# A change to a kernel

A Trainium2 kernel in Tile. Each change is traced through the code before it is run; then its result is given, and at the end why.

## The inputs

The reference program's inputs, by name, type and shape:

~~~text
L0_attn_x: float32 [4, 512, 1024]
L0_attn_w_qkv: float32 [1536, 1024]
L0_attn_b_qkv: float32 [1536]
L0_attn_w_o: float32 [1024, 1024]
L0_attn_b_o: float32 [1024]
L0_ffn_gate_w: float32 [8, 1024]
L0_ffn_base_w: float32 [1024, 1024]
L0_ffn_base_b: float32 [1024]
L0_ffn_lora_A: float32 [8, 16, 1024]
L0_ffn_lora_B: float32 [8, 1024, 16]
~~~

## The kernel

This version passes the check below.

~~~python
import heapq
import math
from contextlib import ExitStack
from functools import partial
import concourse.bass as bass
import concourse.tile as tile
from concourse import mybir
from concourse.masks import make_causal_mask, make_identity
from concourse._compat import with_exitstack
F32 = mybir.dt.float32
AF = mybir.ActivationFunctionType
ALU = mybir.AluOpType
AX = mybir.AxisListType
P = 128
HEADS, KV_HEADS, HD = 32, 8, 32
GROUP = HEADS // KV_HEADS
E, R = 8, 16
LORA_SCALE = 2.0
EPS = 1e-5
MASKED = -1e30
QUADS = P // HD
SIGNAL = 0.1
FILL = 0.3
TILING = 0.4
PAIRED = 0.55
SAFE = 0.6
class Task:
    def __init__(self, at=None):
        self.at, self.then = at, []
    def finish(self, at):
        self.at = at
        then, self.then = self.then, []
        for f in then:
            f()
class Slots:
    def __init__(self, n):
        self.free, self.queue = [0.0] * n, []
    def take(self):
        task = Task()
        if self.free and not self.queue:
            task.finish(heapq.heappop(self.free))
        else:
            self.queue.append(task)
        return task
    def give(self, at):
        if self.queue:
            self.queue.pop(0).finish(at)
        else:
            heapq.heappush(self.free, at)
class Op:
    def __init__(self, urgent, **on):
        self.urgent, self.on = urgent, on
        self.ready = self.seq = self.resume = None
class Step:
    def __init__(self, us, issue, needs=(), bank=False, soon=()):
        self.us, self.issue, self.needs = us, issue, list(needs) + list(soon)
        self.tiled = False
        self.bank, self.soon = bank, soon
        self.done = Task()
class Order:
    ENGINES = ("dve", "act", "pool", "sp")
    def __init__(self, banks):
        self.now = self.at = 0.0
        self.free = dict.fromkeys(self.ENGINES, 0.0)
        self.waiting = {e: [] for e in self.ENGINES}
        self.seq = 0
        self.banks = banks
    def start(self, chain, at=0.0):
        task = Task()
        self._go_on(chain, task, at)
        return task
    def _go_on(self, chain, task, at):
        outer, self.at = self.at, at
        self._goes_on(chain, task, at)
        self.at = outer
    def _goes_on(self, chain, task, at):
        what = next(chain, None)
        if what is None:
            task.finish(at)
        elif isinstance(what, Op):
            self.seq += 1
            what.ready, what.seq = at, self.seq
            what.resume = partial(self._go_on, chain, task)
            for e in what.on:
                self.waiting[e].append(what)
        elif isinstance(what, float):
            self._go_on(chain, task, at + what)
        else:
            tasks = [what] if isinstance(what, Task) else what
            left = [t for t in tasks if t.at is None]
            if not left:
                self._go_on(chain, task, max([at] + [t.at for t in tasks]))
                return
            count = [len(left)]
            def one_more():
                count[0] -= 1
                if not count[0]:
                    self._go_on(chain, task, max([at] + [t.at for t in tasks]))
            for t in left:
                t.then.append(one_more)
    def _next(self):
        best = None
        for e in self.ENGINES:
            ops = self.waiting[e]
            if not ops:
                continue
            start = max(self.free[e], min(op.ready for op in ops))
            op = min(
                (op for op in ops if op.ready <= start + 1e-9), key=lambda op: (op.urgent, op.seq)
            )
            us = op.on[e][0]
            sooner = [
                o for o in ops if o.urgent < op.urgent and o.ready < start + us / 2
            ]
            if sooner:
                op = min(sooner, key=lambda o: (o.ready, o.seq))
                start = max(self.free[e], op.ready)
            if best is None or start < best[0]:
                best = (start, e, op)
        return best
    def run(self, until):
        while True:
            what = self._next()
            if what is None or what[0] > until:
                return
            start, e, op = what
            for other in op.on:
                self.waiting[other].remove(op)
            us, issue = op.on[e]
            issue()
            self.free[e] = start + us
            op.resume(start + us + SIGNAL)
    def _ready(self, step):
        at = 0.0
        for t in step.needs:
            if t.at is None:
                return None
            at = max(at, t.at)
        if step.bank:
            if not self.banks.free:
                return None
            at = max(at, self.banks.free[0])
        return at
    def _take(self, step):
        if step.bank:
            heapq.heappop(self.banks.free)
        step.issue()
    def _choice(self, scores, values, lanes):
        later, ready = [], []
        score = scores[0] if scores else None
        pairs = (
            score is not None
            and values
            and values[0].tiled
            and all(t.at is not None for t in score.needs if t not in score.soon)
        )
        for lane in lanes:
            at = self._ready(lane[0])
            if at is None:
                continue
            later.append(at)
            if at <= self.now:
                if lane is values and pairs:
                    ready.append(lane)
                elif at + SAFE <= self.now:
                    return lane, None
                else:
                    ready.insert(0 if not ready or ready[0] is values else len(ready), lane)
        if ready:
            return ready[0], None
        what = self._next()
        if what is not None:
            later.append(max(what[0], self.now + 1e-6))
        if not later:
            raise RuntimeError("TensorE's work cannot go on")
        return None, min(later)
    def tensor(self, scores, urgent, values, dense):
        while True:
            self.run(self.now)
            dense = [lane for lane in dense if lane]
            lanes = [lane for lane in [scores, *urgent, values] if lane]
            lanes += sorted(dense, key=lambda lane: lane[0].bank)
            if not lanes:
                break
            lane, at = self._choice(scores, values, lanes)
            if lane is None:
                self.now = at
                continue
            steps = [lane.pop(0)]
            us = steps[0].us + TILING * steps[0].tiled
            if lane is scores and values and values[0].tiled:
                at = self._ready(values[0])
                if at is not None and at <= self.now:
                    steps.append(values.pop(0))
                    us = steps[0].us + steps[1].us + PAIRED
            for step in steps:
                self._take(step)
            self.now += us
            for step in steps:
                step.done.finish(self.now + FILL)
        self.run(float("inf"))
@with_exitstack
def kernel_body(
    ctx: ExitStack,
    tc: tile.TileContext,
    x: bass.AP,
    w_qkv: bass.AP,
    b_qkv: bass.AP,
    w_o: bass.AP,
    b_o: bass.AP,
    w_gl: bass.AP,
    w_base: bass.AP,
    b_base: bass.AP,
    w_lora: bass.AP,
    rope: bass.AP,
    out: bass.AP,
):
    nc = tc.nc
    NT, D = x.shape
    S = rope.shape[0]
    NQ = S // P
    ND = D // P
    NH = D // 512
    T = NT // P
    QKV = w_qkv.shape[1]
    KVD = KV_HEADS * HD
    NKT = KVD // P
    GL = E + E * R
    PSUM = bass.MemoryType.PSUM
    QSCALE = 1.0 / math.sqrt(HD)
    BANKS, SOFT = 4, 8
    const = ctx.enter_context(tc.tile_pool(name="const", bufs=1))
    xpool = ctx.enter_context(tc.tile_pool(name="xpool", bufs=1))
    acts = ctx.enter_context(tc.tile_pool(name="acts", bufs=3))
    ropes = ctx.enter_context(tc.tile_pool(name="ropes", bufs=1))
    qpool = ctx.enter_context(tc.tile_pool(name="qpool", bufs=3))
    kvpool = ctx.enter_context(tc.tile_pool(name="kvpool", bufs=3))
    soft = ctx.enter_context(tc.tile_pool(name="soft", bufs=SOFT))
    small = ctx.enter_context(tc.tile_pool(name="small", bufs=2))
    ps_sc = ctx.enter_context(tc.tile_pool(name="ps_sc", bufs=1, space=PSUM))
    ps = ctx.enter_context(tc.tile_pool(name="ps", bufs=BANKS, space=PSUM))
    ctx.enter_context(tc.manual_schedule())
    banks = Slots(BANKS)
    soft_slots, act_slots = Slots(SOFT), Slots(3)
    qT_slots, kT_slots, raw_slots, turn_slots = Slots(3), Slots(3), Slots(2), Slots(1)
    xa_slots, y_slots, w_slots = Slots(1), Slots(1), Slots(2)
    order = Order(banks)
    start = order.start
    def dve(us, urgent, issue):
        return Op(urgent, dve=(us, issue))
    def act(us, urgent, issue):
        return Op(urgent, act=(us, issue))
    def pool(us, urgent, issue):
        return Op(urgent, pool=(us, issue))
    def sp(us, issue):
        return Op(0, sp=(us, issue))
    def copy(n, out, in_):
        return Op(
            0,
            act=(0.15 + n * 0.00085, lambda: nc.scalar.copy(out(), in_())),
            dve=(0.15 + n * 0.00105, lambda: nc.vector.tensor_copy(out(), in_())),
        )
    ident = const.tile([P, P], F32, name="ident")
    make_identity(nc, ident)
    cmask = const.tile([P, P], F32, name="cmask")
    make_causal_mask(nc, cmask, MASKED)
    earlier = const.tile([P, E, E], F32, name="earlier")
    nc.gpsimd.memset(earlier, 1.0)
    nc.gpsimd.affine_select(
        out=earlier,
        in_=earlier,
        compare_op=ALU.is_gt,
        fill=0.0,
        base=0,
        pattern=[[1, E], [-1, E]],
        channel_multiplier=0,
    )
    neg_half = const.tile([P, 1], F32, name="neg_half")
    nc.gpsimd.memset(neg_half, -0.5)
    wqkv_sb = const.tile([P, ND, QKV], F32, name="wqkv_sb")
    rope_sb = const.tile([P, NQ, 2, HD], F32, name="rope_sb")
    bqkv_sb = const.tile([P, QKV], F32, name="bqkv_sb")
    wo_sb = const.tile([P, ND, D], F32, name="wo_sb")
    bo_sb = const.tile([P, D], F32, name="bo_sb")
    wgl_sb = const.tile([P, ND, GL], F32, name="wgl_sb")
    wbase_sb = const.tile([P, ND, D], F32, name="wbase_sb")
    wlora_sb = const.tile([P, D], F32, name="wlora_sb")
    bbase_sb = const.tile([P, D], F32, name="bbase_sb")
    LANDS = 2.0
    RATE = 370.0
    loaded = {}
    def load(name, kb, out, in_):
        loaded[name] = Task()
        return name, kb, out, in_
    def chunks(name, w_sb, w, at, n):
        return [
            load(
                (name, at, c),
                P * n * 4 / 1024,
                w_sb[:, c, at : at + n],
                w[c * P : (c + 1) * P, at : at + n],
            )
            for c in range(ND)
        ]
    def loads(what):
        def lands(name):
            yield LANDS
            loaded[name].finish(order.at)
        for name, kb, out, in_ in what:
            yield sp(kb / RATE, lambda: nc.sync.dma_start(out=out, in_=in_))
            start(lands(name), order.at)
    class Norm:
        def __init__(self, name, urgent):
            self.name, self.urgent = name, urgent
            self.stats = None
        def half(self, src, h):
            if self.stats is None:
                self.stats = small.tile([P, NH, 6], F32, tag="stats", name=f"stats_{self.name}")
            cols = slice(h * 512, (h + 1) * 512)
            yield dve(
                0.69,
                self.urgent,
                lambda: nc.vector.bn_stats(out=self.stats[:, h, :], in_=src()[:, cols]),
            )
        def scale(self):
            name = self.name
            def aggr():
                self.mv = small.tile([P, 2], F32, tag="mv", name=f"mv_{name}")
                nc.vector.bn_aggr(out=self.mv, in_=self.stats)
            def eps():
                self.veps = small.tile([P, 1], F32, tag="veps", name=f"veps_{name}")
                nc.vector.tensor_scalar_add(self.veps, self.mv[:, 1:2], EPS)
            def root():
                self.rstd = small.tile([P, 1], F32, tag="rstd", name=f"rstd_{name}")
                nc.gpsimd.tensor_tensor(out=self.rstd, in0=self.veps, in1=neg_half, op=ALU.pow)
            yield dve(0.2, self.urgent, aggr)
            yield dve(0.15, self.urgent, eps)
            yield pool(0.6, 0, root)
        def apply(self, dst, src, h):
            cols = slice(h * 512, (h + 1) * 512)
            yield dve(
                0.7,
                self.urgent,
                lambda: nc.vector.tensor_scalar(
                    dst()[:, cols],
                    src()[:, cols],
                    self.mv[:, 0:1],
                    self.rstd,
                    ALU.subtract,
                    ALU.mult,
                ),
            )
    def add_half(y, z, h, urgent, either=False):
        cols = slice(h * 512, (h + 1) * 512)
        def issue(engine):
            engine.tensor_tensor(out=y()[:, cols], in0=y()[:, cols], in1=z()[:, cols], op=ALU.add)
        on = {"pool": (1.3, partial(issue, nc.gpsimd))}
        if either:
            on["dve"] = (0.7, partial(issue, nc.vector))
        yield Op(urgent, **on)
    def transposes(dst, src, halves, name, slot):
        steps, ready = [], []
        for h in range(NH):
            ready.append(Task())
            def issue(h=h):
                pt = ps.tile([P, 4, P], F32, tag="ps", name=f"pt_{name}_{h}")
                for c in range(4):
                    at = (4 * h + c) * P
                    nc.tensor.transpose(pt[:, c, :], src()[:, at : at + P], ident)
                def end():
                    yield step.done
                    yield copy(512, lambda: dst()[:, 4 * h : 4 * h + 4, :], lambda: pt)
                    banks.give(order.at)
                    ready[h].finish(order.at)
                step = steps_of[h]
                start(end(), order.now)
            steps.append(Step(0.44, issue, [halves[h], slot], bank=True))
        steps_of = list(steps)
        return steps, ready
    def project(lhsT, w_sb, at, n, name, needs, take, more=None):
        acc = []
        steps = []
        def issue(c):
            if not acc:
                acc.append(ps.tile([P, 512], F32, tag="ps", name=f"acc_{name}"))
            last = c == ND - (more is None)
            nc.tensor.matmul(
                acc[0][:, :n],
                lhsT=lhsT()[:, c, :] if c < ND else more[0](),
                rhs=w_sb[:, c, at : at + n] if c < ND else more[1][:, at : at + n],
                start=(c == 0),
                stop=last,
            )
            if last:
                start(take(acc[0], steps_of[c].done), order.now)
        for c in range(ND + (more is not None)):
            us = 0.858 if n == 512 else 0.24
            steps.append(Step(us, partial(issue, c), needs[c], bank=(c == 0)))
        steps_of = list(steps)
        return steps
    def rotated(acc, b_at, n, i, name, urgent, hold):
        nh, half = n // HD, HD // 2
        yield raw_slots.take()
        raw = ropes.tile([P, 512], F32, tag="raw", bufs=2, name=f"raw_{name}")
        yield dve(
            0.1 + n * 0.00115,
            0,
            lambda: nc.vector.tensor_add(raw[:, :n], acc[:, :n], bqkv_sb[:, b_at : b_at + n]),
        )
        banks.give(order.at)
        yield turn_slots.take()
        turn = ropes.tile([P, 512], F32, tag="turn", name=f"turn_{name}")
        raw3, turn3 = (a[:, :n].rearrange("p (h d) -> p h d", d=HD) for a in (raw, turn))
        for a, b in ((0, half), (half, 0)):
            sin = rope_sb[:, i, 1, a : a + half].unsqueeze(1).to_broadcast([P, nh, half])
            yield dve(
                0.1 + n * 0.00065,
                urgent,
                lambda: nc.vector.tensor_tensor(
                    out=turn3[:, :, a : a + half],
                    in0=raw3[:, :, b : b + half],
                    in1=sin,
                    op=ALU.mult,
                ),
            )
        cos = rope_sb[:, i, 0, :].unsqueeze(1).to_broadcast([P, nh, HD])
        yield pool(
            0.2 + n * 0.0021,
            1,
            lambda: nc.gpsimd.tensor_tensor(out=raw3, in0=raw3, in1=cos, op=ALU.mult),
        )
        yield dve(
            0.1 + n * 0.0012,
            urgent,
            lambda: nc.vector.tensor_add(raw[:, :n], raw[:, :n], turn[:, :n]),
        )
        turn_slots.give(order.at)
        hold.append(raw)
    class Sequence:
        def __init__(self, b):
            self.kT = [None] * NKT
            self.kT_taken = [kT_slots.take() for _ in range(NKT)]
            self.has_k, self.v, self.has_v = {}, {}, {}
            self.b = b
            self.left = [NQ * GROUP] * NKT
        def k_tile(self, kt):
            if self.kT[kt] is None:
                self.kT[kt] = kvpool.tile([P, S], F32, tag="kT", name=f"kT_{self.b}_{kt}")
            return self.kT[kt]
    class Tokens:
        def __init__(self, t):
            self.t, self.i = t, t % NQ
            self.qT, self.has_q = {}, [Task() for _ in range(NH)]
            self.has_y, self.h_half = Task(), [Task() for _ in range(NH)]
            self.aT, self.has_aT = None, [Task() for _ in range(ND)]
            self.aT_taken, self.o_done, self.q_done = Task(), Task(), Task()
            self.low_done, self.hT_taken = Task(), Task()
            self.q_left = [GROUP] * NH
            self.seq = None
    class Job:
        def __init__(self, tok, name, has_k=True, has_q=True):
            self.tok, self.name, self.has_k, self.has_q = tok, name, has_k, has_q
            self.issued, self.in_x = Task(), [Task() for _ in range(NH)]
            self.xn = self.xnT = self.after = None
    tokens = [Tokens(t) for t in range(T)]
    first = T - NQ
    line = tokens[:first] + tokens[first + 1 :] + [tokens[first]]
    jobs = [Job(tok, f"{tok.t}", has_q=tok.t != first) for tok in tokens]
    jobs.append(Job(tokens[first], f"{first}q", has_k=False))
    for n, tok in enumerate(line):
        tok.before = line[n - 1] if n else None
        tok.last = n == T - 1
    def load_x(job):
        yield xa_slots.take()
        if job is not jobs[0]:
            yield has_wk
        rows = slice(job.tok.t * P, (job.tok.t + 1) * P)
        job.xn = xpool.tile([P, D], F32, tag="xa", name=f"xa_{job.name}")
        def lands(h):
            yield LANDS
            job.in_x[h].finish(order.at)
        for h in range(NH):
            cols = slice(h * 512, (h + 1) * 512)
            yield sp(
                P * 512 * 4 / 1024 / RATE,
                lambda: nc.sync.dma_start(out=job.xn[:, cols], in_=x[rows, cols]),
            )
            start(lands(h), order.at)
        job.issued.finish(order.at)
    def load_y(tok):
        last = tok.last
        yield (xa_slots if last else y_slots).take()
        yield has_wqkv
        def issue():
            tag = "xa" if last else "y"
            tok.y = xpool.tile([P, D], F32, tag=tag, name=f"y_{tok.t}")
            nc.sync.dma_start(out=tok.y, in_=x[tok.t * P : (tok.t + 1) * P, :])
        yield sp(P * D * 4 / 1024 / RATE, issue)
        yield LANDS
        tok.has_y.finish(order.at)
    def qkv(job, has_k, has_q):
        tok = job.tok
        t, i, seq = tok.t, tok.i, tok.seq
        norm = Norm(f"1_{job.name}", 3)
        halves = [Task() for _ in range(NH)]
        def normed():
            for h in range(NH):
                yield job.in_x[h]
                yield from norm.half(lambda: job.xn, h)
            yield from norm.scale()
            for h in range(NH):
                yield from norm.apply(lambda: job.xn, lambda: job.xn, h)
                halves[h].finish(order.at)
        start(normed())
        def xnT():
            if job.xnT is None:
                job.xnT = acts.tile([P, ND, P], F32, tag="actT", name=f"T_xn_{job.name}")
            return job.xnT
        taken = Task()
        def take_slot():
            if job.after is not None:
                yield job.after.aT_taken
            yield act_slots.take()
            taken.finish(order.at)
        start(take_slot())
        turns, ready = transposes(xnT, lambda: job.xn, halves, f"xn_{job.name}", taken)
        def free_x():
            yield [s.done for s in turns]
            xa_slots.give(order.at)
            if job is jobs[-1]:
                start(load_y(line[-1]), order.at)
        start(free_x())
        def take_kv(acc, done):
            yield done
            if not has_q:
                act_slots.give(order.at)
            has_v = seq.has_v[i]
            def v_issue():
                seq.v[i] = kvpool.tile([P, KVD], F32, tag="v", bufs=6, name=f"v_{t}")
                nc.vector.tensor_add(
                    seq.v[i], acc[:, KVD : 2 * KVD], bqkv_sb[:, D + KVD : D + 2 * KVD]
                )
            yield dve(0.41, 0, v_issue)
            has_v.finish(order.at)
            yield from rotated(acc, D, KVD, i, f"k_{t}", 2, raw_k)
            k_ready.finish(order.at)
        def turn_k():
            pt = ps.tile([P, 4, P], F32, tag="ps", name=f"pt_k_{t}")
            for kt in range(NKT):
                nc.tensor.transpose(pt[:, kt, :], raw_k[0][:, kt * P : (kt + 1) * P], ident)
            def end():
                yield step_k.done
                raw_slots.give(order.at)
                for kt in range(NKT):
                    yield copy(
                        P,
                        lambda: seq.k_tile(kt)[:, i * P : (i + 1) * P],
                        lambda: pt[:, kt, :],
                    )
                banks.give(order.at)
                seq.has_k[i].finish(order.at)
            start(end(), order.now)
        raw_k, k_ready = [], Task()
        step_k = Step(0.23, turn_k, [k_ready] + seq.kT_taken, bank=True)
        raw_q, q_ready = [[] for _ in range(NH)], [Task() for _ in range(NH)]
        def take_q(h, acc, done):
            yield done
            if h == NH - 1:
                act_slots.give(order.at)
            yield from rotated(acc, h * 512, 512, i, f"q_{t}_{h}", 2, raw_q[h])
            yield qT_slots.take()
            q_ready[h].finish(order.at)
        def turn_q(h):
            pt = ps.tile([P, 4, P], F32, tag="ps", name=f"pt_q_{t}_{h}")
            for c in range(4):
                nc.tensor.transpose(pt[:, c, :], raw_q[h][0][:, c * P : (c + 1) * P], ident)
            def end():
                yield steps_q[h].done
                raw_slots.give(order.at)
                tok.qT[h] = qpool.tile([P, 4, P], F32, tag="qT", name=f"qT_{t}_{h}")
                yield act(
                    0.6, 0, lambda: nc.scalar.activation(tok.qT[h], pt, AF.Copy, scale=QSCALE)
                )
                banks.give(order.at)
                tok.has_q[h].finish(order.at)
            start(end(), order.now)
        steps_q = [Step(0.44, partial(turn_q, h), [q_ready[h]], bank=True) for h in range(NH)]
        def needs(at, n):
            return [
                [ready[c // 4]] + ([loaded["qkv", at, c]] if not t else []) for c in range(ND)
            ]
        def take_aT():
            yield tok.has_q
            yield act_slots.take()
            tok.aT_taken.finish(order.at)
        products, turned = [], []
        if has_k:
            products += project(
                xnT, wqkv_sb, D, 2 * KVD, f"kv_{t}", needs(D, 2 * KVD), take_kv
            )
            turned.append(step_k)
        if has_q:
            for h in range(NH):
                products += project(
                    xnT,
                    wqkv_sb,
                    h * 512,
                    512,
                    f"q_{t}_{h}",
                    needs(h * 512, 512),
                    partial(take_q, h),
                )
            turned += steps_q
            start(take_aT())
        return turns, products, turned
    def attention_out(tok):
        t = tok.t
        norms = Norm(f"2_{t}", 2), Norm(f"3_{t}", 2)
        halves = [Task() for _ in range(NH)]
        summed = [Task() for _ in range(NH)]
        slot = Task()
        def w():
            if not hasattr(tok, "w"):
                tok.w = xpool.tile([P, D], F32, tag="wide", bufs=2, name=f"w_{t}")
            return tok.w
        def take_slot():
            if tok.before is not None:
                yield tok.before.o_done
            yield w_slots.take()
            slot.finish(order.at)
        start(take_slot())
        def take(h, acc, done):
            yield done
            if h == NH - 1:
                act_slots.give(order.at)
                tok.o_done.finish(order.at)
            cols = slice(h * 512, (h + 1) * 512)
            yield dve(0.69, 0, lambda: nc.vector.tensor_add(w()[:, cols], acc, bo_sb[:, cols]))
            banks.give(order.at)
            yield from norms[0].half(w, h)
            halves[h].finish(order.at)
        def sum_half(h):
            yield from norms[0].apply(w, w, h)
            yield from add_half(lambda: tok.y, w, h, 1, tok.last)
            yield from norms[1].half(lambda: tok.y, h)
            summed[h].finish(order.at)
        def rest():
            yield halves
            yield tok.has_y
            yield from norms[0].scale()
            for h in range(NH):
                start(sum_half(h), order.at)
            yield summed
            yield from norms[1].scale()
            for h in range(NH):
                yield from norms[1].apply(w, lambda: tok.y, h)
                tok.h_half[h].finish(order.at)
        start(rest())
        first = [loaded["o", 0, c] for c in range(ND)]
        steps = []
        for h in range(NH):
            needs = [
                ([tok.has_aT[ND - 2], slot] if not c else [tok.has_aT[c]])
                + ([first[c]] if not t else [])
                for c in range(ND)
            ]
            steps += project(
                lambda: tok.aT, wo_sb, h * 512, 512, f"o_{t}_{h}", needs, partial(take, h)
            )
        return steps
    def gate(t, logits_ps, w):
        lg = small.tile([P, E], F32, tag="lg", name=f"lg_{t}")
        yield dve(0.16, 2, lambda: nc.vector.tensor_copy(lg, logits_ps))
        nmax = small.tile([P, 1], F32, tag="gmax", name=f"gmax_{t}")
        yield dve(0.16, 2, lambda: nc.vector.tensor_reduce(nmax, lg, AX.X, ALU.max, negate=True))
        own = lg.unsqueeze(2).to_broadcast([P, E, E])
        other = lg.unsqueeze(1).to_broadcast([P, E, E])
        ex = small.tile([P, E], F32, tag="ex", name=f"ex_{t}")
        def exps():
            yield act(0.3, 1, lambda: nc.scalar.activation(ex, lg, AF.Exp, bias=nmax))
        has_ex = start(exps(), order.at)
        above = small.tile([P, E, E], F32, tag="above", bufs=1, name=f"above_{t}")
        tied = small.tile([P, E, E], F32, tag="tied", bufs=1, name=f"tied_{t}")
        rank = small.tile([P, E], F32, tag="rank", name=f"rank_{t}")
        for us, issue in (
            (0.3, lambda: nc.vector.tensor_tensor(out=above, in0=other, in1=own, op=ALU.is_gt)),
            (0.3, lambda: nc.vector.tensor_tensor(out=tied, in0=other, in1=own, op=ALU.is_equal)),
            (0.3, lambda: nc.vector.tensor_tensor(out=tied, in0=tied, in1=earlier, op=ALU.mult)),
            (0.3, lambda: nc.vector.tensor_tensor(out=above, in0=above, in1=tied, op=ALU.add)),
            (0.22, lambda: nc.vector.tensor_reduce(rank, above, AX.X, ALU.add)),
        ):
            yield dve(us, 2, issue)
        yield has_ex
        total = small.tile([P, 1], F32, tag="gtot", name=f"gtot_{t}")
        yield dve(
            0.25,
            2,
            lambda: nc.vector.scalar_tensor_tensor(
                w, rank, 2.0, ex, ALU.is_lt, ALU.mult, accum_out=total
            ),
        )
        yield dve(0.16, 2, lambda: nc.vector.reciprocal(total, total))
        yield dve(
            0.23,
            2,
            lambda: nc.vector.tensor_scalar(w, w, total, LORA_SCALE, ALU.mult, ALU.mult),
        )
    def ffn(tok):
        t = tok.t
        def hT():
            if not hasattr(tok, "hT"):
                tok.hT = acts.tile([P, ND, P], F32, tag="actT", name=f"T_h_{t}")
            return tok.hT
        taken = Task()
        def take_slot():
            yield tok.h_half[0]
            yield act_slots.take()
            taken.finish(order.at)
            tok.hT_taken.finish(order.at)
        start(take_slot())
        turns, ready = transposes(hT, lambda: tok.w, tok.h_half, f"h_{t}", taken)
        low_in = Task()
        def take_gl(gl, done):
            yield done
            w = small.tile([P, E], F32, tag="w", name=f"w_{t}")
            yield from gate(t, gl[:, :E], w)
            tok.low = small.tile([P, E, R], F32, tag="low", bufs=1, name=f"low_{t}")
            yield dve(
                0.29,
                2,
                lambda: nc.vector.tensor_tensor(
                    out=tok.low,
                    in0=gl[:, E:GL].rearrange("p (e r) -> p e r", r=R),
                    in1=w.unsqueeze(2).to_broadcast([P, E, R]),
                    op=ALU.mult,
                ),
            )
            banks.give(order.at)
            low_in.finish(order.at)
        def turn_low():
            pt = ps.tile([P, 4, P], F32, tag="ps", name=f"pt_low_{t}")
            nc.tensor.transpose(pt[:, 0, :], tok.low.rearrange("p e r -> p (e r)"), ident)
            def end():
                yield step_low.done
                tok.lowT = small.tile([P, P], F32, tag="lowT", bufs=1, name=f"lowT_{t}")
                yield copy(P, lambda: tok.lowT, lambda: pt[:, 0, :])
                banks.give(order.at)
                tok.low_done.finish(order.at)
            start(end(), order.now)
        step_low = Step(0.11, turn_low, [low_in], bank=True)
        norm = Norm(f"4_{t}", 3)
        halves = [Task() for _ in range(NH)]
        added, out_halves = [Task() for _ in range(NH)], [Task() for _ in range(NH)]
        def take(n, acc, done):
            yield done
            cols = slice(n * 512, (n + 1) * 512)
            yield dve(
                0.69, 0, lambda: nc.vector.tensor_add(tok.w[:, cols], acc, bbase_sb[:, cols])
            )
            banks.give(order.at)
            yield from norm.half(lambda: tok.w, n)
            halves[n].finish(order.at)
        def out_half(h):
            yield from norm.apply(lambda: tok.w, lambda: tok.w, h)
            yield from add_half(lambda: tok.y, lambda: tok.w, h, 2, tok.last)
            added[h].finish(order.at)
            cols = slice(h * 512, (h + 1) * 512)
            yield sp(
                0.7,
                lambda: nc.sync.dma_start(
                    out=out[t * P : (t + 1) * P, cols], in_=tok.y[:, cols]
                ),
            )
            yield LANDS
            out_halves[h].finish(order.at)
        def rest():
            yield halves
            act_slots.give(order.at)
            yield from norm.scale()
            for h in range(NH):
                start(out_half(h), order.at)
            yield added
            w_slots.give(order.at)
            yield out_halves
            if not tok.last:
                y_slots.give(order.at)
        start(rest())
        def needs(name, at, more=()):
            return [
                [ready[c // 4]] + ([loaded[name, at, c]] if not t else []) for c in range(ND)
            ] + list(more)
        gl = project(
            hT,
            wgl_sb,
            0,
            GL,
            f"gl_{t}",
            [[r, loaded["gl"]] if not t else [r] for r in (ready[c // 4] for c in range(ND))],
            take_gl,
        )
        f = [
            project(
                hT,
                wbase_sb,
                n * 512,
                512,
                f"f_{t}_{n}",
                needs("base", 0, [[tok.low_done] + ([loaded["lora"]] if not t else [])]),
                partial(take, n),
                more=(lambda: tok.lowT, wlora_sb),
            )
            for n in range(NH)
        ]
        return turns, gl + f[0][:ND] + f[1][:2] + f[0][ND:] + f[1][2:], [step_low]
    class Group:
        def __init__(self, tok, at, n):
            self.tok, self.seq, self.at, self.n = tok, tok.seq, at, n
            self.kt = at // GROUP
            self.name = f"{tok.t}_{at}"
            self.parts = 2 if self.tok in line[-2:] else 1
            self.exps, self.normed = [Task() for _ in range(QUADS)], [Task() for _ in range(QUADS)]
            self.pr, self.prT = [None] * QUADS, [None] * QUADS
            self.has_prT = [Task() for _ in range(QUADS)]
    def scores(g):
        tok, seq = g.tok, g.seq
        i, n = tok.i, (tok.i + 1) * P
        sc = ps_sc.tile([P, QUADS, 512], F32, tag="sc", name=f"sc_{g.name}")
        for c in range(g.n):
            for r in range(QUADS):
                rows = slice(r * HD, (r + 1) * HD)
                nc.tensor.matmul(
                    sc[:, r, c * n : (c + 1) * n],
                    lhsT=tok.qT[g.kt][rows, (g.at + c) % GROUP, :],
                    rhs=seq.kT[g.kt][rows, :n],
                    start=True,
                    stop=True,
                )
        sc4 = sc[:, :, : g.n * n].rearrange("p r (c k) -> p r c k", c=g.n)
        nmax = small.tile([P, QUADS, GROUP], F32, tag="nmax", name=f"nmax_{g.name}")
        total = small.tile([P, QUADS, GROUP], F32, tag="total", name=f"total_{g.name}")
        rtot = small.tile([P, QUADS, GROUP], F32, tag="rtot", name=f"rtot_{g.name}")
        def quadrant(r):
            yield soft_slots.take()
            pr = soft.tile([P, GROUP, P], F32, tag="soft", name=f"pr_{g.name}_{r}")
            pr = g.pr[r] = pr.rearrange("p a b -> p (a b)")
            for c in range(g.n):
                yield act(
                    0.42 + n * 0.00092,
                    1,
                    lambda: nc.scalar.activation(
                        pr[:, c * n : (c + 1) * n],
                        sc4[:, r, c, :],
                        AF.Exp,
                        bias=nmax[:, r, c : c + 1],
                        accum_out=total[:, r, c : c + 1],
                    ),
                )
            g.exps[r].finish(order.at)
            yield dve(0.17, 1, lambda: nc.vector.reciprocal(rtot[:, r, : g.n], total[:, r, : g.n]))
            for c in range(g.n):
                yield pool(
                    0.3 + n * 0.00085,
                    1,
                    lambda: nc.gpsimd.tensor_scalar(
                        pr[:, c * n : (c + 1) * n],
                        pr[:, c * n : (c + 1) * n],
                        rtot[:, r, c : c + 1],
                        1.0,
                        ALU.mult,
                        ALU.mult,
                    ),
                )
            g.normed[r].finish(order.at)
        def softmax():
            yield g.scored.done
            tok.q_left[g.kt] -= g.n
            if not tok.q_left[g.kt]:
                qT_slots.give(order.at)
            seq.left[g.kt] -= g.n
            if not seq.left[g.kt]:
                kT_slots.give(order.at)
            q = QUADS // g.parts
            for r0 in range(0, QUADS, q):
                some = slice(r0, r0 + q)
                diag = sc4[:, some, :, i * P : n]
                yield dve(
                    0.15 + q * g.n * 0.135,
                    1,
                    lambda: nc.vector.tensor_tensor(
                        out=diag,
                        in0=diag,
                        in1=cmask.unsqueeze(1).unsqueeze(1).to_broadcast([P, q, g.n, P]),
                        op=ALU.add,
                    ),
                )
                yield dve(
                    0.15 + q * g.n * n * 0.00105,
                    1,
                    lambda: nc.vector.tensor_reduce(
                        nmax[:, some, : g.n], sc4[:, some], AX.X, ALU.max, negate=True
                    ),
                )
                for r in range(r0, r0 + q):
                    start(quadrant(r), order.at)
        start(softmax(), order.now)
    def turn(g, r):
        m = g.n * (g.tok.i + 1)
        pt = ps.tile([P, 4, P], F32, tag="ps", name=f"pt_p_{g.name}_{r}")
        for j in range(m):
            nc.tensor.transpose(pt[:, j, :], g.pr[r][:, j * P : (j + 1) * P], ident)
        def end():
            yield g.turned[r].done
            soft_slots.give(order.at)
            yield soft_slots.take()
            prT = g.prT[r] = soft.tile([P, NQ, P], F32, tag="soft", name=f"prT_{g.name}_{r}")
            yield copy(m * P, lambda: prT[:, :m, :], lambda: pt[:, :m, :])
            banks.give(order.at)
            g.has_prT[r].finish(order.at)
        start(end(), order.now)
    def values(g):
        tok, i = g.tok, g.tok.i
        if tok.aT is None:
            tok.aT = acts.tile([P, ND, P], F32, tag="actT", name=f"aT_{tok.t}")
        av = ps.tile([P, GROUP, P], F32, tag="ps", name=f"av_{g.name}")
        for c in range(g.n):
            for j in range(i + 1):
                for r in range(QUADS):
                    head = g.kt * GROUP + r
                    nc.tensor.matmul(
                        av[r * HD : (r + 1) * HD, c, :],
                        lhsT=g.seq.v[j][:, head * HD : (head + 1) * HD],
                        rhs=g.prT[r][:, c * (i + 1) + j, :],
                        start=(j == 0),
                        stop=(j == i),
                    )
        def end():
            yield g.valued.done
            for r in range(QUADS):
                soft_slots.give(order.at)
            yield copy(
                g.n * P, lambda: tok.aT[:, g.at : g.at + g.n, :], lambda: av[:, : g.n, :]
            )
            banks.give(order.at)
            for c in range(g.n):
                tok.has_aT[g.at + c].finish(order.at)
        start(end(), order.now)
    has_wk, has_wqkv = Task(), Task()
    def all_loads():
        q = chunks("qkv", wqkv_sb, w_qkv, 0, D)
        rotate = [
            load("rope", 128, rope_sb, rope.rearrange("(i p) a d -> p i a d", p=P)),
            load("bqkv", 768, bqkv_sb, b_qkv.broadcast_to([P, QKV])),
        ]
        early = chunks("qkv", wqkv_sb, w_qkv, D, 2 * KVD) + q[:2] + rotate + q[2:4]
        then = q[4:]
        for c in range(ND):
            loaded["qkv", 512, c] = loaded["qkv", 0, c]
        late = (
            chunks("o", wo_sb, w_o, 0, D)
            + [
                load("bo", 512, bo_sb, b_o.broadcast_to([P, D])),
                load("gl", 544, wgl_sb, w_gl.rearrange("(c p) e -> p c e", p=P)),
            ]
            + chunks("base", wbase_sb, w_base, 0, D)
            + [
                load("lora", 512, wlora_sb, w_lora),
                load("bbase", 512, bbase_sb, b_base.broadcast_to([P, D])),
            ]
        )
        def chain():
            yield jobs[0].issued
            yield from loads(early)
            has_wk.finish(order.at)
            yield jobs[1].issued
            yield from loads(then)
            has_wqkv.finish(order.at)
            yield from loads(late)
        start(chain())
    all_loads()
    sequences = [Sequence(b) for b in range(T // NQ)]
    for tok in tokens:
        tok.seq = sequences[tok.t // NQ]
        tok.seq.has_k[tok.i], tok.seq.has_v[tok.i] = Task(), Task()
    for n, job in enumerate(jobs):
        at = line.index(job.tok) if job.has_q else n
        job.after = line[at - 1] if at > 2 else line[0] if at == 2 else None
        start(load_x(job))
    for tok in line[:-1]:
        start(load_y(tok))
    score_lane, value_lane, turn_lanes, dense_lanes = [], [], [], []
    groups = []
    for tok in line:
        n = min(GROUP, NQ // (tok.i + 1))
        groups += [Group(tok, at, n) for at in range(0, ND, n)]
    *groups, g0, g1 = groups
    groups.insert(len(groups) - 1, g1)
    groups.insert(len(groups) - 4, g0)
    for k, g in enumerate(groups):
        tok = g.tok
        blocks = g.n * (tok.i + 1)
        needs = [tok.has_q[g.kt]] + [tok.seq.has_k[i] for i in range(tok.i + 1)]
        soon = groups[k - 1].exps if k else []
        if k > 1:
            needs += [s.done for s in groups[k - 2].turned]
        g.scored = Step(0.218 * blocks, partial(scores, g), needs, soon=soon)
        g.turned = [
            Step(0.109 * blocks, partial(turn, g, r), [g.normed[r]], bank=True)
            for r in range(QUADS)
        ]
        needs = g.has_prT + [tok.seq.has_v[i] for i in range(tok.i + 1)] + [tok.aT_taken]
        g.valued = Step(0.218 * blocks, partial(values, g), needs, bank=True)
        g.scored.tiled = g.valued.tiled = True
        score_lane.append(g.scored)
        value_lane += g.turned + [g.valued]
    left = list(jobs)
    for n in range(T + 2):
        if n > 1:
            dense_lanes.append(attention_out(line[n - 2]))
        while n < T and left and (left[0].tok.t <= line[n].t or n == T - 1):
            job = left.pop(0)
            turns, dense, turns_after = qkv(job, job.has_k, job.has_q)
            turn_lanes += [turns, turns_after]
            dense_lanes.append(dense)
        if n > 1:
            turns, dense, turn_low = ffn(line[n - 2])
            turn_lanes += [turns, turn_low]
            dense_lanes.append(dense)
    order.tensor(score_lane, turn_lanes, value_lane, dense_lanes)
def _arrays(inputs):
    import numpy as np
    a = {k: np.asarray(v) for k, v in inputs.items()}
    x = a["L0_attn_x"]
    b, s, d = x.shape
    half = HD // 2
    paired = np.concatenate([np.arange(half) * 2, np.arange(half) * 2 + 1])
    per = P // HD
    heads = np.array(
        [
            (kt * per + r) * GROUP + j
            for kt in range(KV_HEADS // per)
            for j in range(GROUP)
            for r in range(per)
        ]
    )
    q_cols = (heads[:, None] * HD + paired[None, :]).ravel()
    k_cols = d + (np.arange(KV_HEADS)[:, None] * HD + paired[None, :]).ravel()
    v_cols = d + KV_HEADS * HD + np.arange(KV_HEADS * HD)
    order = np.concatenate([q_cols, k_cols, v_cols])
    o_rows = (heads[:, None] * HD + np.arange(HD)[None, :]).ravel()
    one = np.float32(1.0)
    freq = one / np.float32(10000.0) ** (np.arange(0, HD, 2, dtype=np.float32) / np.float32(HD))
    angle = np.arange(s, dtype=np.float32)[:, None] * freq[None, :].astype(np.float32)
    cos, sin = np.cos(angle), np.sin(angle)
    rope = np.stack(
        [np.concatenate([cos, cos], 1), np.concatenate([-sin, sin], 1)], axis=1
    ).astype(np.float32)
    e, r, _ = a["L0_ffn_lora_A"].shape
    lora_a = a["L0_ffn_lora_A"].reshape(e * r, d)
    laid = {
        "x": x.reshape(b * s, d),
        "w_qkv": a["L0_attn_w_qkv"].T[:, order],
        "b_qkv": a["L0_attn_b_qkv"][order][None, :],
        "w_o": a["L0_attn_w_o"].T[o_rows, :],
        "b_o": a["L0_attn_b_o"][None, :],
        "w_gl": np.concatenate([a["L0_ffn_gate_w"], lora_a], axis=0).T,
        "w_base": a["L0_ffn_base_w"].T,
        "b_base": a["L0_ffn_base_b"][None, :],
        "w_lora": a["L0_ffn_lora_B"].transpose(0, 2, 1).reshape(e * r, d),
        "rope": rope,
    }
    return {k: np.ascontiguousarray(v) for k, v in laid.items()}, (b, s, d)
def kernel(**inputs):
    import concourse.bacc as _bacc
    import concourse.tile as _tile
    from concourse.bass_utils import run_bass_kernel_spmd as _run
    laid, shape = _arrays(inputs)
    nc = _bacc.Bacc("TRN2", target_bir_lowering=False, num_devices=1)
    arrays, args = {}, []
    for name, a in laid.items():
        arrays[f"in_{name}_dram"] = a
        args.append(
            nc.dram_tensor(
                f"in_{name}_dram", a.shape, mybir.dt.from_np(a.dtype), kind="ExternalInput"
            ).ap()
        )
    args.append(
        nc.dram_tensor(
            "out_0_dram", (shape[0] * shape[1], shape[2]), F32, kind="ExternalOutput"
        ).ap()
    )
    with _tile.TileContext(nc) as tc:
        kernel_body(tc, *args)
    r = _run(nc, [arrays], core_ids=[0])
    return r.results[0]["out_0_dram"].reshape(shape)
~~~

## The check

Each version is built for the chip and then run in the instruction-level simulator with its race detector on. The run must end, and the outputs must be finite and agree with the reference within bounds. A version can fail by a data race, a semaphore race, a deadlock, NaN or inf, wrong values, a read of memory that it has not written, or a refusal by the build. The simulator fills memory that was never written with NaN and refuses most reads of bytes that still belong to an earlier tile. Tile gives a tile its slot at its first write; tiles of one tag take their slots in the order in which the code first writes them, while other ready work may be reordered; a deadlock over slots is found when the kernel is built.

## Change 1, to the kernel above

~~~diff
--- before.py
+++ after.py
@@ -145,29 +145,35 @@
         if step.bank:
             heapq.heappop(self.banks.free)
         step.issue()
+    def _is_ready(self, step):
+        at = self._ready(step)
+        return at is not None and at <= self.now
+    def _comes(self, step):
+        return all(t.at is not None for t in step.needs if t not in step.soon)
     def _choice(self, scores, values, lanes):
-        later, ready = [], []
+        later, ready, last = [], [], []
         score = scores[0] if scores else None
-        pairs = (
-            score is not None
-            and values
-            and values[0].tiled
-            and all(t.at is not None for t in score.needs if t not in score.soon)
-        )
+        value = values[0] if values and values[0].tiled else None
+        waiting = []
+        if score is not None and value is not None:
+            if self._comes(score):
+                waiting.append(values)
+            if self._comes(value) and not self._is_ready(value):
+                waiting.append(scores)
         for lane in lanes:
             at = self._ready(lane[0])
             if at is None:
                 continue
             later.append(at)
             if at <= self.now:
-                if lane is values and pairs:
-                    ready.append(lane)
+                if any(lane is w for w in waiting):
+                    last.append(lane)
                 elif at + SAFE <= self.now:
                     return lane, None
                 else:
-                    ready.insert(0 if not ready or ready[0] is values else len(ready), lane)
-        if ready:
-            return ready[0], None
+                    ready.append(lane)
+        if ready or last:
+            return (ready + last)[0], None
         what = self._next()
         if what is not None:
             later.append(max(what[0], self.now + 1e-6))
@@ -188,11 +194,9 @@
                 continue
             steps = [lane.pop(0)]
             us = steps[0].us + TILING * steps[0].tiled
-            if lane is scores and values and values[0].tiled:
-                at = self._ready(values[0])
-                if at is not None and at <= self.now:
-                    steps.append(values.pop(0))
-                    us = steps[0].us + steps[1].us + PAIRED
+            if lane is scores and values and values[0].tiled and self._is_ready(values[0]):
+                steps.append(values.pop(0))
+                us = steps[0].us + steps[1].us + PAIRED
             for step in steps:
                 self._take(step)
             self.now += us
@@ -1007,8 +1011,8 @@
             Step(0.109 * blocks, partial(turn, g, r), [g.normed[r]], bank=True)
             for r in range(QUADS)
         ]
-        needs = g.has_prT + [tok.seq.has_v[i] for i in range(tok.i + 1)] + [tok.aT_taken]
-        g.valued = Step(0.218 * blocks, partial(values, g), needs, bank=True)
+        needs = [tok.seq.has_v[i] for i in range(tok.i + 1)] + [tok.aT_taken]
+        g.valued = Step(0.218 * blocks, partial(values, g), needs, bank=True, soon=g.has_prT)
         g.scored.tiled = g.valued.tiled = True
         score_lane.append(g.scored)
         value_lane += g.turned + [g.valued]
~~~

### Trace

1. The hunks, in order.
- Hunk 1: adds `_is_ready` and `_comes`, and rewrites `_choice`. `pairs` becomes the list `waiting`, and deferred lanes go to `last`. This is host Python that picks which TensorE step is traced next. It indirectly touches the trace order of tags `sc`, `ps`, `soft`, `actT`, `qT`, `kT`, `raw`, `nmax`, `total`, `rtot`.
- Hunk 2: the pairing test in `tensor` now calls `_is_ready(values[0])`.
- Hunk 3: `g.has_prT` moves from `needs` to `soon=` of `g.valued`.
- No shape, index, `bufs`, operand or engine instruction is edited.

2. Hunk 3: can `values(g)` be traced before `g.prT[r]` exists? `Step.__init__` sets `self.needs = list(needs) + list(soon)`, so the four `has_prT` tasks are still in `needs`. `_ready` runs `for t in step.needs: if t.at is None: return None`. `has_prT[r].finish` follows the `copy` into `prT` in `turn.end`, and an `Op` resumes only after `issue()`. The writer is therefore traced before the matmul that reads `g.prT[r][:, c * (i + 1) + j, :]`. `self.soon` is read only by `_comes`. The constructor line closes this.

3. Hunk 2. Old: `at = self._ready(values[0])`, then `at is not None and at <= self.now`. New: the same two tests inside `_is_ready`. `_ready` changes no state, since it only reads `self.banks.free[0]`. The score step has `bank=False`, so popping it first leaves the bank for the value step. The two forms are equivalent.

4. Order among just-ready lanes. The old line is `ready.insert(0 if not ready or ready[0] is values else len(ready), lane)`. Lane order is scores, urgent, values, dense. Three cases with `pairs` true:
- values and dense A, B ready: old gives [values], then [A, values], then [A, values, B], and picks A. New gives ready=[A, B], last=[values], and picks A.
- An urgent lane U ready as well: both pick U.
- values alone: both pick values.

With `pairs` false and values just ready ahead of A, the old code inserted A at index 0 and picked A. The new code gives [values, A] and picks values. This is a small shift in schedule, and only among lanes whose `_ready` has passed.

5. The new rule: scores goes into `waiting` when `self._comes(value) and not self._is_ready(value)`. `value` is set only when `values[0].tiled`, which means all four `turned` steps of that group are already popped.

Can the builder stall or raise? Suppose scores is ready but deferred. If another lane is ready, it is returned. If none is, `if ready or last: return (ready + last)[0]` returns scores. A step is therefore returned whenever any lane is ready, as before. Both lanes can be in `waiting`, but scores enters only when value is not ready, so values is then not in `last`. The `RuntimeError` needs `later` empty, and that condition is unchanged. Scores cannot starve either: other lanes are finite, and the deferral ends once value is ready.

`any(lane is w ...)` compares by identity, and so does `t not in step.soon`, because `Task` defines no `__eq__`. Empty `scores` gives `score=None` and `waiting=[]`.

6. The schedule changes, so each tag must hold under any order that `_ready` allows. Tag `sc` has 1 buffer of 4×512×4 = 8192 B, which is 4 banks; with 4 `ps` banks that makes 8, unchanged. Score k needs `groups[k - 1].exps`, still in `needs` through `soon`. All readers of `sc` k-1 (mask add, max, four sets of `Exp`) are traced before score k writes. Delaying score k only widens that gap.

7. Tags `nmax`, `total`, `rtot` have 2 buffers each.
- k=0 and k=1 take the two slots.
- From k=2, `needs += [s.done for s in groups[k - 2].turned]`, and each turn needs `g.normed[r]`, which follows the last reader of `rtot`.
- The last group obeys the same lines.

Slot reuse is closed by that `needs` line in any order.

8. Tag `soft` has 8 buffers, mirrored by `soft_slots`.
- `quadrant` takes 4 slots for `pr`.
- `turn.end` gives one and takes one for `prT`.
- `values.end` gives 4.

Can the queue jam? Group k-1 holds 4 as `pr` when its `exps` finish. Score k needs only the turns of k-2 done, so k-2 may hold 4 as `prT`: 8 in use, and the four `quadrant` takes of k queue up. Turns of k-1 sit in `value_lane` behind `valued` of k-2, whose end gives 4 after `done`.

The next step on TensorE could be turn (k-1, 0), and its `give` comes at a later `done`. The `then` callbacks fire at `step.done.finish` directly after issue, so the 4 slots from valued k-2 reach the queued quadrants first.

Now the case where score k is issued after turn (k-2, 3) but before that turn's `end` takes its slot. That `end` runs at the turn's own `done.finish`, before score k can be ready. The give and take of a turn therefore meet an empty queue, or a queue already served. Deferring scores makes its takes later, never earlier than these needs allow.

9. Tag `ps` has 4 buffers, mirrored by `banks`. `_take` pops `banks.free` only after `_ready` saw it non-empty, and each `banks.give` follows the traced evacuating copy, add or multiply.

With scores deferred, more dense chains may open. Could four `project` accumulators hold every bank while waiting on a step that needs a fifth? Candidates:
- `f[0]` and `f[1]` wait on `tok.low_done`, which needs a bank for `turn_low`.
- An `o` chain starts only with `has_aT[ND - 2]` and may wait for `has_aT[7]`, which needs banks for turns and values.
- A `kv` chain needs `ready[1]`, which needs a bank for the second transposes.

A jam needs all four held at once. Dense lanes come after urgent and values in `lanes`, and `sorted(dense, key=... bank)` puts chains already open first. After its last matmul, `gl` frees its bank through `gate` with no further bank. The stuck set can include f0, f1, one `o` and one `kv`. The `kv` chain's second transpose is an urgent lane, ready as soon as `halves[1]` finishes and a bank is free. It outranks new dense openers, except inside the 0.6 `SAFE` window. The full timeline cannot be run by hand, so this stays possible. A deferred score step takes no bank, and the dense steps that run in its place would have run right after it anyway.

10. Tags without a `Slots` mirror include `v` (6 buffers), `stats`, `mv`, `veps`, `rstd` (2), `low`, `lowT`, `above`, `tied` (1). `v` holds up to 4 per sequence plus 2 of the next. Run-ahead of qkv is bounded by `job.after.aT_taken` and `act_slots`, both unedited. `v_6` reuses the slot of `v_0`, read by the values of token 3. Job 6 waits for the `aT_taken` of token 5, which needs an `actT` slot among 3; job 6's `xnT` needs another. The `aT` of tokens 3, 4 and 5 would fill all three, so one must be freed first, and in value-lane order that needs token 3's values done. The slot count closes it for `v_6`.

The norm tags depend on timing: a third `Norm` writing `stats` while two are unread could block VectorE's queue. The shift here is about one dense step of 0.858, so the exposure is small but not excluded.

11. Weighing. No engine instruction or operand is edited, and Tile derives semaphores from the traced accesses. The riskiest moved item is the `prT` read in `values`, closed by `list(needs) + list(soon)`. The remaining faults are only possible ones: a bank jam in the builder (step 9) or a slot deadlock on a two-buffer norm tag (step 10). Neither is shown by the printed lines. The forecast is a pass.

Verdict before the run: it passes the check (chance of passing: 85 in 100).

### Result

The version deadlocked.

~~~text
DeadlockException: Deadlock detected!
Tile stats_2_5_3694 (needed by I-3708, InstBNStats from kernel.py::327) is waiting for a slot of tag 'stats' of pool 'small' (bufs=2); all of that tag's slots are held by stats_1_8_3623, stats_3_4_3687.
Tile pt_p_6_1_3_3768 (needed by I-3769, InstMatmult from kernel.py::914) is waiting for a slot of tag 'ps' of pool 'ps' (bufs=4); all of that tag's slots are held by acc_o_5_1_3689, pt_p_6_1_0_3741, pt_p_6_1_1_3747, pt_p_6_1_2_3756.
If the tiles on a line above must be live at the same time, raise bufs= for their tag or give some of them another tag.
  line 1095, in kernel: with _tile.TileContext(nc) as tc:
~~~

## Trying a fix

Step 10 names it: VectorE's bn_stats into stats_2_5 is the third write while stats_1_8 and stats_3_4 await bn_aggr, with bufs=2. One xa slot plus two w_slots permit three live norms, so stats, mv, veps and rstd each need three buffers; pt_p_6_1_3 waits behind.

~~~diff
--- before.py
+++ after.py
@@ -320,5 +320,7 @@
         def half(self, src, h):
             if self.stats is None:
-                self.stats = small.tile([P, NH, 6], F32, tag="stats", name=f"stats_{self.name}")
+                self.stats = small.tile(
+                    [P, NH, 6], F32, tag="stats", bufs=3, name=f"stats_{self.name}"
+                )
             cols = slice(h * 512, (h + 1) * 512)
             yield dve(
@@ -330,11 +332,11 @@
             name = self.name
             def aggr():
-                self.mv = small.tile([P, 2], F32, tag="mv", name=f"mv_{name}")
+                self.mv = small.tile([P, 2], F32, tag="mv", bufs=3, name=f"mv_{name}")
                 nc.vector.bn_aggr(out=self.mv, in_=self.stats)
             def eps():
-                self.veps = small.tile([P, 1], F32, tag="veps", name=f"veps_{name}")
+                self.veps = small.tile([P, 1], F32, tag="veps", bufs=3, name=f"veps_{name}")
                 nc.vector.tensor_scalar_add(self.veps, self.mv[:, 1:2], EPS)
             def root():
-                self.rstd = small.tile([P, 1], F32, tag="rstd", name=f"rstd_{name}")
+                self.rstd = small.tile([P, 1], F32, tag="rstd", bufs=3, name=f"rstd_{name}")
                 nc.gpsimd.tensor_tensor(out=self.rstd, in0=self.veps, in1=neg_half, op=ALU.pow)
             yield dve(0.2, self.urgent, aggr)
~~~

The xa slot admits one first norm and w_slots admit two tokens, each with one live tile per norm tag, so three buffers cover every order. The traced order stays the same. With padding the additions come to about 160 bytes per partition, and roughly 900 appear free. The remaining risk is a second deadlock later in the changed order, on an unmirrored single-buffer tag such as low, lowT or above; a pass is likelier. Chance of passing: 84 in 100.

The patched version passed the check.

The run confirms that the build finishes and the check passes with three buffers on the four norm tags; the patched version was not run on a chip. The patch cures the fault for the check, adds no order and keeps the whole change, giving up only a little SBUF. `mv`, `veps` and `rstd` were raised in the same try, so their need is not proven alone. A `Slots(2)` mirror for `stats` could also bound it.

## Why change 1 failed

Tile gives a tile its slot at its first write, and under `tc.manual_schedule()` the traced order fixes which VectorE instruction stands in front. A write that waits for a slot is therefore likely to hold back the `bn_aggr` that would free one. `stats` has no `Slots` mirror, so `Order` never counts it. Modelled timing alone protected these lines before the change.

On a chip. The build stops while the instructions are being ordered, so no program exists and nothing reaches a chip.

The trace in hindsight. Step 10 reached the place and left it open: "The shift here is about one dense step of 0.858, so the exposure is small but not excluded." The size of the shift and the smallness of the exposure were both assumed; "not excluded" was right. A deferred scores lane stays in `last` for as many ready steps as come before the value step is ready, and every later choice shifts with them. The live `stats` tiles were never counted against `bufs=2` of `small`.

Step 11's "Neither is shown by the printed lines" is therefore wrong about the shortfall. Only the moment of overlap needed a run, and 85 was too high. Step 1's list of tags whose trace order moves also left out `stats`.

Step 9's "would have run right after it anyway" was also unchecked. Its bank jam did not occur: `Order` finished, and three of the four `ps` holders are `pt_p` tiles, not accumulators. The patched version keeps those lines and builds.

To carry over. When a change alters a hand-written scheduler's trace order, list each tag that its slot model does not mirror, count the tiles of that tag that the dependencies allow live at once, and compare with `bufs`. A count above `bufs` can deadlock where the waiting write may stand in front of an instruction that must run before a slot is freed. If nothing but modelled timing keeps such an order away, only timing protected the earlier version.
